# A change to a kernel

A Trainium2 kernel in raw Bass. Each change is traced through the code before it is run; then its result is given, and at the end why.

## The inputs

From the reference program:

~~~python
kernel_name = 'mk_lm_tower_d1_tok_ids256_r4_c5d1f5'
~~~

The reference program's inputs, by name, type and shape:

~~~text
x: int32 [2, 2048]
L0_tok_a_n: float32 [50257, 64]
L0_tok_b_n: float32 [50257, 64]
L0_tok_rule_transform: float32 [100, 64, 64]
L0_tok_token_rules: int32 [50257]
L0_tok_proj_w: float32 [64, 64]
L0_tok_proj_b: float32 [64]
L0_attn_key_matrices: float32 [8, 64, 64]
L0_attn_query_matrices: float32 [8, 64, 64]
L0_attn_value_in_matrices: float32 [8, 64, 64]
L0_attn_value_out_matrices: float32 [8, 64, 64]
L0_ffn_Wq_pk: float32 [64, 512]
L0_ffn_pk_keys: float32 [2, 64, 8, 32]
L0_ffn_Wq: float32 [64, 512]
L0_ffn_keys_table: float32 [32768, 64]
L0_ffn_values_table: float32 [32768, 64]
L0_ffn_Wo: float32 [512, 64]
~~~

## The kernel

This version passes the check below. Parts that the changes do not touch are left out, as marked.

~~~python
import math
from contextlib import ExitStack
import numpy as np
import concourse.bass as bass
from concourse import mybir
F32 = mybir.dt.float32
BF16 = mybir.dt.bfloat16
I32 = mybir.dt.int32
U32 = mybir.dt.uint32
ALU = mybir.AluOpType
ACT = mybir.ActivationFunctionType
AX = mybir.AxisListType.X
P = 128
BANK = 512
BLK = BANK // P
EPS = 1e-5
LOWEST = -3.0e38
TOPK = 16
RSQRT_SEED = 0x5F3759DF
ROUND = 1.5 * 2.0**23
def two_pi_parts():
    c1 = np.float32(6.28125)
    c2 = np.float32(np.floor((2 * math.pi - float(c1)) * 2.0**26) / 2.0**26)
    c3 = np.float32(2 * math.pi - float(c1) - float(c2))
    return float(c1), float(c2), float(c3)
def staircase():
    runs, at = [], 0
    for a in range(TOPK):
        n = TOPK // (a + 1)
        if runs and runs[-1][2] == n:
            runs[-1][1] += 1
        else:
            runs.append([a, 1, n, at])
        at += n
    return runs, at
def lm_block(nc, x, a_n, b_n, rule_transform, token_rules, proj_w, proj_b, key_m, query_m, vin_m,
             vout_m, wq_pk, pk_keys, wq, keys_table, values_table, wo, out):
    NB, S = x.shape
    T = S // P
    VOCAB, D = a_n.shape
    H = key_m.shape[0]
    PAIRS = H // 2
    NRULES = rule_transform.shape[0]
    RC = NRULES // 2
    MG = 5
    RG = RC // MG
    NKEYS = pk_keys.shape[1]
    ROWS = keys_table.shape[0]
    HROWS = ROWS // H
    NP = 2 * H
    RUNS, NC = staircase()
    SLOTS = 4
    EQH = 2
    LEAD = 3
    RING = LEAD + 1
    GT = 4
    CODE = 2 * ROWS
    assert CODE * NC < 2**24
    RS = RG // 5
    assert LEAD == 3 and T > 2 * LEAD
    assert H == 8 and RG == 5 * RS and H // EQH == 4
    assert D == 64 and NKEYS == D and NRULES % (2 * MG) == 0
    kv_table = nc.dram_tensor("kv_table", [ROWS, 2 * D], F32, kind="Internal").ap()
    plan = [("embed", 0), ("rows", 0)]
    rows_beside = lambda t: 0 < t and t + 1 < T
    def plan_front(t):
        if t < T:
            if (t + 1) % GT == 0 and t + 1 < T:
                plan.append(("embed", (t + 1) // GT))
            plan.append(("front", t))
    for t in range(LEAD):
        plan_front(t)
        plan.append(("choice", t))
        if t == 0:
            plan.append(("rows", 1))
    for t in range(T):
        if t:
            plan.append(("back", t - 1))
        plan_front(t + LEAD)
    plan.append(("back", T - 1))
    def choice_beside(att, t, head):
        if head % 2 == 0 and att == 2 and t + LEAD < T:
            return t + LEAD, head // 2
        if head % 2 == 0 and (att == 1 and t > LEAD or att == 2 and t == T - LEAD):
            return (t - 1 if att == 1 else T - 1), H // 2 + head // 2
    heads_at = {}
    for t in range(T):
        if t == 0:
            places = ([("front", 1, h) for h in (5, 7)] + [("front", 2, h) for h in (1, 2, 4, 6)] +
                      [("front", 3, h) for h in (1, 3)])
        elif t == 1:
            places = [("back", 0, h) for h in (0, 1, 3, 5)] + [("front", 4, h) for h in (1, 3, 5, 7)]
        elif t + LEAD < T:
            places = ([("back", t - 1, h) for h in (1, 3, 5, 7)] +
                      [("front", t + LEAD, h) for h in (1, 3, 5, 7)])
        elif t < T - 1:
            places = [("back", t - 1, h) for h in range(H)]
        else:
            places = [("back", t - 1, h) for h in (1, 3, 5, 7)] + [("back", t, h) for h in (3, 3, 5, 5)]
        for h in range(H):
            heads_at.setdefault(places[h], []).append((t, h))
    order = [(1 if what == "front" else 2, t) for what, t in plan if what in ("front", "back")]
    n_chunks = lambda t: (t + BLK) // BLK
    first_chunk, first_head, CHUNKS = {}, {}, 0
    for n, at in enumerate(order):
        first_chunk[at], first_head[at] = CHUNKS, n * H
        CHUNKS += H * n_chunks(at[1])
    with ExitStack() as ctx:
        def sb(name, shape, dt=F32):
            return ctx.enter_context(nc.sbuf_tensor(name, shape, dt))
        def sem(name):
            return ctx.enter_context(nc.semaphore(name))
# ... lines 113 to 126 left out
        A = sb("A", [P, NP * NKEYS])
        Wq = sb("Wq", [P, H * D])
        projT = sb("projT", [P, 2 * D])
        projb = sb("projb", [P, 1])
        ident = sb("ident", [P, P])
# ... lines 132 to 144 left out
        h1 = sb("h1", [P, RING, D])
        stats = sb("stats", [P, 6])
        meanvar = sb("meanvar", [P, 2])
        rs = sb("rs", [P, 4])
        xd = sb("xd", [P, 2, D])
        x2T = sb("x2T", [P, P])
        qT2 = sb("qT2", [P, RING, PAIRS, P])
        q1 = sb("q1", [P, H, P])
        q2 = sb("q2", [P, H, P])
        work = sb("work", [P, EQH * TOPK * NC])
# ... lines 155 to 165 left out
        G = sb("G", [P, SLOTS, TOPK, 2 * D])
# ... lines 167 to 175 left out
        bank = [ctx.enter_context(nc.psum_tensor(f"bank{i}", [P, BANK], F32)) for i in range(8)]
        SB, TB, VB, FB = bank[0:4], bank[4], bank[5:7], bank[7]
# ... lines 178 to 191 left out
        s_fT = sem("fourier_transposed"); s_fTs = sem("fourier_transposed_in_sbuf")
# ... lines 193 to 202 left out
        s_x2 = sem("x2_ready"); s_x2T = sem("x2_transposed"); s_x2Ts = sem("x2T_in_sbuf")
        s_sim = sem("pk_scores"); s_sims = sem("pk_scores_in_sbuf")
        s_q2 = sem("q2"); s_q2s = sem("q2_in_sbuf")
        s_fd = sem("final_less_max"); s_fe = sem("final_exp")
        s_row = sem("rows_chosen")
# ... lines 208 to 212 left out
        with nc.Block() as setup:
            @setup.sync
            def _(sp):
                def load(dst, src):
                    sp.dma_start(dst, src).then_inc(s_wload, 16)
# ... lines 218 to 235 left out
                def step(ins):
                    steps[0] += 1
                    ins.then_inc(s_pool, 1)
                    pool.wait_ge(s_pool, steps[0])
# ... lines 240 to 255 left out
            @setup.scalar
            def _(act):
                act.wait_ge(s_wload, 16 * 11)
                act.wait_ge(s_rules, 32)
                act.dma_start(kv_table[:, 0:D], keys_table).then_inc(s_table, 16)
                act.dma_start(kv_table[:, D:2 * D], values_table).then_inc(s_table, 16)
                act.wait_ge(s_wT, 1)
                act.wait_ge(s_zero, 1)
                for dst, src in ((KT, SB[0]), (QT, SB[1]), (VinT, SB[2])):
                    nc.scalar.copy(dst, src[0:D, :])
# ... lines 266 to 272 left out
                last.then_inc(s_wTs, 1)
                act.wait_ge(s_wP, 1)
                nc.scalar.copy(M1[0:D, :], SB[0][0:D, :])
                nc.scalar.copy(WX1[0:D, :, 0:D], SB[1][0:D, :].rearrange("p (n e) -> p n e", e=D))
# ... lines 277 to 279 left out
            @setup.tensor
            def _(pe):
                pe.wait_ge(s_wload, 16 * 11)
                pe.wait_ge(s_const, 1)
                i64 = ident[0:D, 0:D]
                for n in range(H):
# ... lines 286 to 289 left out
                for c in range(4):
                    nc.tensor.transpose(SB[3][:, c * D:(c + 1) * D], rawWpk[:, c * P:(c + 1) * P], i64)
                    nc.tensor.transpose(SB[3][:, 256 + c * D:256 + (c + 1) * D], rawPk[:, c * P:(c + 1) * P], i64)
                nc.tensor.transpose(TB[0:D, 0:D], rawProj[:, 0:D], i64).then_inc(s_wT, 1)
                pe.wait_ge(s_wTs, 1)
                for n in range(H):
                    c = slice(n * D, (n + 1) * D)
# ... lines 297 to 301 left out
                last.then_inc(s_wP, 1)
                pe.wait_ge(s_wPs, 1)
                pe.wait_ge(s_rules, 32)
            @setup.vector
            def _(dve):
                for zero in (M1[D:P, :], A[D:P, :], Wq[D:P, :], projT[D:P, :], fT[D:P, :], q1[:], q2[:], WX1[:], WX2[:]):
                    last = nc.vector.memset(zero, 0.0)
                last.then_inc(s_cleared, 1)
                dve.wait_ge(s_cleared, 1)
                nc.vector.memset(WX1[D:D + 1, :, D:D + 1], 1.0)
                nc.vector.memset(WX2[D:D + 1, :, D:D + 1], 1.0)
                nc.vector.memset(pkD, 0.0).then_inc(s_zero, 1)
                nc.vector.memset(x1[:, :, D:D + 1], 1.0)
                nc.vector.memset(v2[:, :, :, D:D + 1], 1.0)
        def batch(b):
            with nc.Block() as block:
                @block.sync
                def _(sp):
                    x_tiles = x.rearrange("b (t p) -> b p t", p=P)
                    out_tiles = out.rearrange("b (t p) e -> b t p e", p=P)
                    with nc.allow_non_contiguous_dma(reason="one id for each partition"):
                        sp.dma_start(ids[:], x_tiles[bass.ds(b, 1), :, :].rearrange("o p t -> p (o t)")).then_inc(s_ids, 16)
                    for t in range(T):
                        sp.wait_ge(s_h, order.index((2, t)) + 1)
                        sp.dma_start(out_tiles[bass.ds(b, 1), t, :, :].rearrange("o p e -> p (o e)"),
                                     obuf[:, t % 2, :]).then_inc(s_out[t % 2], 16)
                    for n in range(2):
                        sp.wait_ge(s_out[n], 16 * T // 2)
                @block.gpsimd
                def _(pool):
                    def embedding(g):
                        if g >= 2:
                            pool.wait_ge(s_fT, GT * (g - 1))
                        for j in range(GT):
                            t = g * GT + j
                            at = bass.IndirectOffsetOnAxis(ap=ids[:, t:t + 1].bitcast(U32), axis=0)
                            e = g % 2
                            pool.indirect_dma_start(e_a[:, e, j, :], None, a_n, at).then_inc(s_emb[e], 16)
                            pool.indirect_dma_start(e_b[:, e, j, :], None, b_n, at).then_inc(s_emb[e], 16)
                            pool.indirect_dma_start(rule_i[:, e, j:j + 1], None, token_rules.unsqueeze(1), at).then_inc(s_emb[e], 16)
                    pool.wait_ge(s_ids, 16)
                    embedding(0)
                    embedding(1)
                    pool.wait_ge(s_table, 32)
                    for t in range(T):
                        g = (t + LEAD + 1) // GT
                        if (t + LEAD + 1) % GT == 0 and 2 <= g < T // GT:
                            embedding(g)
                        pool.wait_ge(s_row, t + 1)
                        for h in range(H):
                            n = t * H + h
# ... lines 353 to 366 left out
                def _(act):
                    def attention(att, t):
                        g0, n0, n = first_chunk[att, t], first_head[att, t], n_chunks(t)
                        widths = [min(BLK, t + 1 - BLK * c) * P for c in range(n)]
                        total = H * n
                        def copy_probsT(k):
                            g, width = g0 + k, widths[k % n]
                            act.wait_ge(s_tr, g + 1)
                            if g >= 2:
                                act.wait_ge(s_pv, g - 1)
                            nc.scalar.copy(probsT[:, g % 2, 0:width], TB[:, 0:width]).then_inc(s_pt, 1)
                        def copy_zT(h):
                            act.wait_ge(s_pv, g0 + (h + 1) * n)
                            if n0 + h >= 2:
                                act.wait_ge(s_y, n0 + h - 1)
                            nc.scalar.copy(zT[:, h % 2, :], VB[h % 2][0:D + 1, 0:P]).then_inc(s_zTs, 1)
                        def new_keys(k):
                            if att == 2 and k < total and k % (2 * n) == 0:
                                copy_pair(t, k // (2 * n), g0 + k)
                        for k in range(min(4, total)):
                            new_keys(k)
                        for k in range(total + 2):
                            if n > 1 and 1 <= k <= total:
                                copy_probsT(k - 1)
                            if k < total:
                                h, c, g = k // n, k % n, g0 + k
                                if c == 0:
                                    beside(att, t, h)
                                    act.wait_ge(s_max, n0 + h + 1)
                                if g >= 4:
                                    act.wait_ge(s_tr, g - 3)
                                nc.scalar.activation(probs[:, g % 4, 0:widths[c]], SB[g % 4][:, 0:widths[c]], ACT.Exp,
                                                     bias=nmax[:, h:h + 1]).then_inc(s_exp, 1)
                            if n == 1 and 1 <= k <= total:
                                copy_probsT(k - 1)
                            new_keys(k + 4)
                            if k >= 2 and (k - 1) % n == 0:
                                copy_zT((k - 1) // n - 1)
                    def copy_pair(t, c, g):
                        act.wait_ge(s_comb, t * H + 2 * c + 2)
                        hs = slice(2 * c, 2 * c + 2)
                        nc.scalar.copy(k_rows[:, c * P:(c + 1) * P].rearrange("p (h f) -> p h f", f=D),
                                       kv[:, hs, 0:D]).then_inc(s_ks, 1)
                        nc.scalar.copy(v2[:, t, hs, 0:D], kv[:, hs, D:2 * D]).then_inc(s_vs, 1)
                        act.wait_ge(s_kT, t * PAIRS + c + 1)
                        nc.scalar.copy(k2T[:, c, t * P:(t + 1) * P], SB[g % 4][:, 0:P]).then_inc(s_kTs, 1)
                    def embed(g):
                        act.wait_ge(s_angle, g + 1)
                        nc.scalar.activation(trig[:, 2:4, :, :], trig[:, 2:4, :, :], ACT.Sin).then_inc(s_trig, 1)
                    def row_step(t, step):
                        done = t + 1
                        if step == 0:
                            act.wait_ge(s_fT, done)
                            nc.scalar.copy(fT[0:D, :], FB[0:D, 0:P]).then_inc(s_fTs, 1)
                        elif step == 1:
                            act.wait_ge(s_base, done)
                            if t:
                                act.wait_ge(s_mask, t * RG)
                            nc.scalar.activation(base2[:], FB[:, P:2 * P], ACT.Identity, bias=projb[:, 0:1])
                            nc.scalar.activation(rule_row[:], FB[:, 2 * P:3 * P], ACT.Identity,
                                                 bias=half[:, 0:1]).then_inc(s_bases, 1)
                        elif step == 7:
                            act.wait_ge(s_ruled, done * RG)
                            nc.scalar.copy(hT[:], FB[0:D, 0:P]).then_inc(s_hTs, 1)
                    def rows_end(t):
                        act.wait_ge(s_xT, t + 1)
                        nc.scalar.copy(x1T[:, t * P:(t + 1) * P], FB[:, 2 * P:3 * P]).then_inc(s_xTs, 1)
                    def choice_step(t, step):
                        if step == 4:
                            act.wait_ge(s_fd, t + 1)
                            w = weight[:, t % RING, :, :]
                            nc.scalar.activation(w, w, ACT.Exp).then_inc(s_fe, 1)
                    def beside(att, t, h):
                        if att == 1 and rows_beside(t):
                            row_step(t + 1, h)
                        if att == 2 and h == 7 and t + LEAD < T:
                            choice_step(t + LEAD, 4)
                    def front(t):
                        done = t + 1
                        act.wait_ge(s_q1, done)
                        for r in range(2):
                            rows = slice(r * D, (r + 1) * D)
                            last = nc.scalar.copy(q1[rows, r:H:2, :], FB[rows, :].rearrange("p (c q) -> p c q", q=P))
                        last.then_inc(s_q1s, 1)
                        attention(1, t)
                        if rows_beside(t):
                            rows_end(t + 1)
                        act.wait_ge(s_x2T, done)
                        nc.scalar.copy(x2T[:], FB[:, 0:P]).then_inc(s_x2Ts, 1)
                        act.wait_ge(s_sim, done)
                        if t:
                            act.wait_ge(s_row, t)
                        for n in range(2):
                            last = nc.scalar.copy(work[:, n * BANK:(n + 1) * BANK], SB[n][:, :])
                        last.then_inc(s_sims, 1)
                        act.wait_ge(s_q2, done)
                        nc.scalar.mul(qT2[:, t % RING, :, :], FB[:, :].rearrange("p (c q) -> p c q", q=P),
                                      float(D) ** -0.5).then_inc(s_q2s, 1)
                    def back(t):
                        act.wait_ge(s_q2s, t + 1)
                        for r in range(2):
                            rows = slice(r * D, (r + 1) * D)
                            last = nc.scalar.copy(q2[rows, r:H:2, :], qT2[rows, t % RING, :, :])
                        last.then_inc(s_q2p, 1)
                        attention(2, t)
                    for what, t in plan:
                        if what == "embed":
                            embed(t)
                        elif what == "rows":
                            for step in range(H):
                                row_step(t, step)
                            rows_end(t)
                        elif what == "choice":
                            for step in range(H):
                                choice_step(t, step)
                        elif what == "front":
                            front(t)
                        elif what == "back":
                            back(t)
                @block.tensor
                def _(pe):
                    def attention(att, t):
                        g0, n0, n = first_chunk[att, t], first_head[att, t], n_chunks(t)
                        blocks = [min(BLK, t + 1 - BLK * c) for c in range(n)]
                        total = H * n
                        def scores(k):
                            h, c, g = k // n, k % n, g0 + k
                            if g >= 4:
                                pe.wait_ge(s_exp, g - 3)
                            if att == 2 and k % (2 * n) == 0:
                                pair = h // 2
                                pe.wait_ge(s_ks, t * PAIRS + pair + 1)
                                nc.tensor.transpose(SB[g % 4][:, 0:P], k_rows[:, pair * P:(pair + 1) * P],
                                                    ident[:]).then_inc(s_kT, 1)
                                pe.wait_ge(s_vs, t * PAIRS + pair + 1)
                                pe.wait_ge(s_kTs, t * PAIRS + pair + 1)
                            keys = slice(c * BANK, c * BANK + blocks[c] * P)
                            q = (q1 if att == 1 else q2)[:, h, :]
                            k_all = x1T[:, keys] if att == 1 else k2T[:, h // 2, keys]
                            diagonal = c == n - 1
                            last = nc.tensor.matmul(SB[g % 4][:, 0:blocks[c] * P], q, k_all, start=True, stop=not diagonal)
                            if diagonal:
                                last = nc.tensor.matmul(SB[g % 4][:, (blocks[c] - 1) * P:blocks[c] * P], ident_bf[:],
                                                        mask[:], start=False, stop=True)
                            last.then_inc(s_qk, 1)
                        def transposes(k):
                            g = g0 + k
                            pe.wait_ge(s_exp, g + 1)
                            if g >= 1:
                                pe.wait_ge(s_pt, g)
                            for j in range(blocks[k % n]):
                                last = nc.tensor.transpose(TB[:, j * P:(j + 1) * P],
                                                           probs[:, g % 4, j * P:(j + 1) * P], ident[:])
                            last.then_inc(s_tr, 1)
                        def weigh_values(k):
                            h, c, g = k // n, k % n, g0 + k
                            pe.wait_ge(s_pt, g + 1)
                            if c == 0 and n0 + h >= 2:
                                pe.wait_ge(s_acc, n0 + h - 1)
                            for j in range(blocks[c]):
                                at = c * BLK + j
                                v = x1[:, at, :] if att == 1 else v2[:, at, h, :]
                                last = nc.tensor.matmul(VB[h % 2][0:D + 1, 0:P], v, probsT[:, g % 2, j * P:(j + 1) * P],
                                                        start=at == 0, stop=at == t)
                            last.then_inc(s_pv, 1)
                        def project(h):
                            pe.wait_ge(s_zTs, n0 + h + 1)
                            nc.tensor.matmul(VB[h % 2][:, 0:D + 1], zT[:, h % 2, :], (WX1 if att == 1 else WX2)[:, h, :],
                                             start=True, stop=True).then_inc(s_y, 1)
                        for k in range(min(4, total)):
                            scores(k)
                        for k in range(total + 2):
                            values_first = n > 1 and k % n == 0
                            if values_first and k:
                                weigh_values(k - 1)
                            if k < total:
                                if k % n == 0 and att == 1 and rows_beside(t):
                                    row_step(t + 1, k // n)
                                transposes(k)
                            if k + 4 < total:
                                scores(k + 4)
                            if 1 <= k <= total and not values_first:
                                weigh_values(k - 1)
                            if k >= 2 and (k - 1) % n == 0:
                                project((k - 1) // n - 1)
                        pe.wait_ge(s_h, order.index((att, t)) + 1)
                    def row_step(t, step):
                        done = t + 1
                        if step == 0:
                            if t % GT == 0:
                                pe.wait_ge(s_four, t // GT + 1)
                            nc.tensor.transpose(FB[0:D, 0:P], e_a[:, t // GT % 2, t % GT, :], ident[:]).then_inc(s_fT, 1)
                        elif step == 1:
                            pe.wait_ge(s_fTs, done)
                            nc.tensor.matmul(FB[:, P:2 * P], projT[:], fT[:], start=True, stop=True)
                            nc.tensor.matmul(FB[:, 2 * P:3 * P], rule_of[:, t:t + 1].to_broadcast([P, P]), ident[:],
                                             start=True, stop=True).then_inc(s_base, 1)
                        elif step < 7:
                            for g in range((step - 2) * RS, (step - 1) * RS):
                                pe.wait_ge(s_mask, t * RG + g + 1)
                                for j in range(MG):
                                    c = g * MG + j
                                    last = nc.tensor.matmul(FB[0:D, 0:P], rules[:, c, :], masked[:, g % 2, j, :],
                                                            start=c == 0, stop=c == RC - 1)
                                last.then_inc(s_ruled, 1)
                        elif step == 7:
                            pe.wait_ge(s_hTs, done)
                            nc.tensor.transpose(FB[:, P:P + D], hT[:], ident[0:D, 0:D]).then_inc(s_h0, 1)
                    def rows_end(t):
                        pe.wait_ge(s_xd, t + 1)
                        nc.tensor.transpose(FB[:, 2 * P:3 * P], xd[:].rearrange("p r f -> p (r f)"), ident[:]).then_inc(s_xT, 1)
                        pe.wait_ge(s_xTs, t + 1)
                    def front(t):
                        done = t + 1
                        for c in range(PAIRS):
                            last = nc.tensor.matmul(FB[:, c * P:(c + 1) * P], M1[:, c * P:(c + 1) * P],
                                                    x1T[:, t * P:(t + 1) * P], start=True, stop=True)
                        last.then_inc(s_q1, 1)
                        pe.wait_ge(s_q1s, done)
                        attention(1, t)
                        if rows_beside(t):
                            rows_end(t + 1)
                        pe.wait_ge(s_x2, done)
                        nc.tensor.transpose(FB[:, 0:P], xd[:].rearrange("p r f -> p (r f)"), ident[:]).then_inc(s_x2T, 1)
                        pe.wait_ge(s_x2Ts, done)
                        for n in range(2):
                            last = nc.tensor.matmul(SB[n][:, :], x2T[:], A[:, n * BANK:(n + 1) * BANK], start=True, stop=True)
                        last.then_inc(s_sim, 1)
                        for c in range(PAIRS):
                            last = nc.tensor.matmul(FB[:, c * P:(c + 1) * P], Wq[:, c * P:(c + 1) * P], x2T[:],
                                                    start=True, stop=True)
                        last.then_inc(s_q2, 1)
                        pe.wait_ge(s_sims, done)
                        pe.wait_ge(s_q2s, done)
                    def back(t):
                        pe.wait_ge(s_q2p, t + 1)
                        attention(2, t)
                    for what, t in plan:
                        if what == "rows":
                            for step in range(H):
                                row_step(t, step)
                            rows_end(t)
                        elif what == "front":
                            front(t)
                        elif what == "back":
                            back(t)
                @block.vector
                def _(dve):
                    steps = [0]
                    def link(ins):
                        steps[0] += 1
                        ins.then_inc(s_dve, 1)
                        dve.wait_ge(s_dve, steps[0])
                    V = nc.vector
                    def divide_ids():
# ... lines 622 to 624 left out
                        hi, lo = float(VOCAB // 256 * 256), float(VOCAB % 256)
                        dve.wait_ge(s_ids, 16)
                        link(V.tensor_copy(f, ids[:]))
                        link(V.tensor_scalar(r0, f, inv, None, ALU.mult))
# ... lines 629 to 636 left out
                    def embed(g):
# ... lines 638 to 646 left out
                        link(V.scalar_tensor_tensor(cs, sn, -1.0, sn, ALU.mult, ALU.max))
                        V.tensor_scalar(cs, cs, -1.0, math.pi / 2, ALU.mult, ALU.add).then_inc(s_angle, 1)
                        dve.wait_ge(s_trig, g + 1)
                        dve.wait_ge(s_emb[g % 2], 16 * 3 * GT * (g // 2 + 1))
                        a, bb = e_a[:, g % 2, :, :], e_b[:, g % 2, :, :]
                        V.tensor_tensor(a, a, cs, ALU.mult)
                        link(V.tensor_tensor(bb, bb, sn, ALU.mult))
                        V.tensor_copy(rule_of[:, g * GT:(g + 1) * GT], rule_i[:, g % 2, :])
                        V.tensor_tensor(a, a, bb, ALU.add).then_inc(s_four, 1)
                    def layernorm_scale(src):
                        v, y, u = rs[:, 0:1], rs[:, 1:2], rs[:, 2:3]
                        link(V.bn_stats(stats[:], src))
                        link(V.bn_aggr(meanvar[:], stats[:]))
                        link(V.tensor_scalar(v, meanvar[:, 1:2], EPS, None, ALU.add))
                        link(V.tensor_scalar(u.bitcast(I32), v.bitcast(I32), 1, None, ALU.logical_shift_right))
                        link(V.tensor_scalar(y.bitcast(I32), u.bitcast(I32), -1.0, float(RSQRT_SEED), ALU.mult, ALU.add))
                        for _ in range(3):
                            link(V.tensor_scalar(u, y, y, v, ALU.mult, ALU.mult))
                            link(V.tensor_scalar(u, u, -0.5, 1.5, ALU.mult, ALU.add))
                            link(V.tensor_tensor(y, y, u, ALU.mult))
                    def combine_at(stage, tile, place):
                        for t, h in heads_at.get((stage, tile, place), ()):
                            n = t * H + h
                            slot = n % SLOTS
                            uses = len(range(slot, T * H, SLOTS))
                            if t:
                                dve.wait_ge(s_ks, (t - 1) * PAIRS + h // 2 + 1)
                                dve.wait_ge(s_vs, (t - 1) * PAIRS + h // 2 + 1)
                            dve.wait_ge(s_g[slot], 256 * (n // SLOTS + 1))
                            w = weight[:, t % RING, h, :].unsqueeze(2).to_broadcast([P, TOPK, 2 * D])
                            rows = G[:, slot, :, :]
                            link(V.tensor_tensor(rows, rows, w, ALU.mult))
                            last = V.tensor_reduce(kv[:, h, :], rows.rearrange("p r f -> p f r"), AX, ALU.add)
                            last.then_inc(s_comb, 1)
                    def attention(att, t):
                        g0, n0, n = first_chunk[att, t], first_head[att, t], n_chunks(t)
                        widths = [min(BLK, t + 1 - BLK * c) * P for c in range(n)]
                        before, total = (h0[:], h1[:, t % RING, :]) if att == 1 else (h1[:, t % RING, :], obuf[:, t % 2, :])
                        def add(h):
                            dve.wait_ge(s_y, n0 + h + 1)
                            y = VB[h % 2]
                            link(V.reciprocal(rec[:, h % 2:h % 2 + 1], y[:, D:D + 1]))
                            last = V.scalar_tensor_tensor(total, y[:, 0:D], rec[:, h % 2:h % 2 + 1],
                                                          total if h else before, ALU.mult, ALU.add)
                            last.then_inc(s_acc, 1)
                            dve.wait_ge(s_acc, n0 + h + 1)
                        for h in range(H + 2):
                            if h < H:
                                for c in range(n):
                                    g = g0 + h * n + c
                                    dve.wait_ge(s_qk, g + 1)
                                    dst = nmax[:, h:h + 1] if n == 1 else mx[:, h % 2, c:c + 1]
                                    last = V.tensor_reduce(dst, SB[g % 4][:, 0:widths[c]], AX, ALU.max, negate=n == 1)
                                if n > 1:
                                    link(last)
                                    last = V.tensor_reduce(nmax[:, h:h + 1], mx[:, h % 2, 0:n], AX, ALU.max, negate=True)
                                last.then_inc(s_max, 1)
                            if att == 1 and rows_beside(t) and h <= H:
                                row_step(t + 1, h)
                            if h < H and choice_beside(att, t, h):
                                choice_step(*choice_beside(att, t, h))
                            combine_at("front" if att == 1 else "back", t, h)
                            if h >= 2:
                                add(h - 2)
                        nc.vector.sem_inc(s_h, 1)
                    def top8(values, largest, index, rank, n):
                        ranks = slice(rank, rank + 8)
                        for j in range(n):
                            last = V.max(largest[:, j, ranks], values[:, j, :])
                        link(last)
                        for j in range(n):
                            last = V.max_index(index[:, j, ranks], largest[:, j, ranks], values[:, j, :])
                        if rank + 8 < TOPK:
                            for j in range(n):
                                last = V.match_replace(values[:, j, :], largest[:, j, ranks], values[:, j, :], LOWEST)
                        link(last)
                    def row_step(t, step):
                        done = t + 1
                        if 1 <= step < 6:
                            dve.wait_ge(s_bases, done)
                            for g in range((step - 1) * RS, step * RS):
                                if t * RG + g >= 2:
                                    dve.wait_ge(s_ruled, t * RG + g - 1)
                                for j in range(MG):
                                    last = V.scalar_tensor_tensor(masked[:, g % 2, j, :], rule_row[:],
                                                                  2.0 * (g * MG + j), base2[:], ALU.is_equal, ALU.mult)
                                last.then_inc(s_mask, 1)
                        elif step == 8:
                            dve.wait_ge(s_h0, done)
                            link(V.tensor_copy(h0[:], FB[:, P:P + D]))
                            layernorm_scale(h0[:])
                            V.tensor_scalar(xd[:], h0[:].unsqueeze(1).to_broadcast([P, 2, D]), meanvar[:, 0:1],
                                            rs[:, 1:2], ALU.subtract, ALU.mult)
                            V.tensor_scalar(x1[:, t, 0:D], h0[:], meanvar[:, 0:1], rs[:, 1:2],
                                            ALU.subtract, ALU.mult).then_inc(s_xd, 1)
                    def front(t):
                        attention(1, t)
                        h = h1[:, t % RING, :]
                        layernorm_scale(h)
                        if rows_beside(t):
                            dve.wait_ge(s_xT, t + 2)
                        V.tensor_scalar(xd[:], h.unsqueeze(1).to_broadcast([P, 2, D]), meanvar[:, 0:1], rs[:, 1:2],
                                        ALU.subtract, ALU.mult).then_inc(s_x2, 1)
                    def choice_step(t, step):
                        done = t + 1
                        w = weight[:, t % RING, :, :]
                        if step == 0:
                            dve.wait_ge(s_sims, done)
                            top8(scores_pk, sv, si, 0, NP)
                        elif step == 1:
                            top8(scores_pk, sv, si, 8, NP)
                            s0, s1, i0, i1 = sv[:, 0:H, :], sv[:, H:NP, :], si[:, 0:H, :], si[:, H:NP, :]
                            link(V.scalar_tensor_tensor(jrow[:], i1, float(NKEYS), head_row[:], ALU.mult, ALU.add))
                            for a, rows, n, at in RUNS:
                                for dst, left, right in ((cand, s0, s1), (cand_row, i0, jrow)):
                                    if rows == 1:
                                        o, l, r = (dst[:, :, at:at + n], left[:, :, a:a + 1].to_broadcast([P, H, n]),
                                                   right[:, :, 0:n])
                                    else:
                                        shape = [P, H, rows, n]
                                        o = dst[:, :, at:at + rows * n].rearrange("p h (a b) -> p h a b", b=n)
                                        l = left[:, :, a:a + rows].unsqueeze(3).to_broadcast(shape)
                                        r = right[:, :, 0:n].unsqueeze(2).to_broadcast(shape)
                                    last = V.tensor_tensor(o, l, r, ALU.add)
                            link(last)
                            link(V.tensor_tensor(cand_row[:], cand_row[:], place[:].unsqueeze(1).to_broadcast([P, H, NC]),
                                                 ALU.add))
                        elif step == 2:
                            top8(cand, fv, fpos, 0, H)
                        elif step == 3:
                            top8(cand, fv, fpos, 8, H)
                            V.tensor_tensor(w, fv[:], fv[:, :, 0:1].to_broadcast([P, H, TOPK]), ALU.subtract).then_inc(s_fd, 1)
                            link(V.tensor_scalar(fcode[:], fpos[:], float(CODE), None, ALU.mult))
                        else:
                            hs = slice((step - 4) * EQH, (step - 3) * EQH)
                            far = work[:].rearrange("p (h r c) -> p h r c", h=EQH, c=NC)
                            shape = [P, EQH, TOPK, NC]
                            link(V.tensor_tensor(far, cand_row[:, hs, :].unsqueeze(2).to_broadcast(shape),
                                                 fcode[:, hs, :].unsqueeze(3).to_broadcast(shape), ALU.subtract))
                            link(V.tensor_reduce(fcode[:, hs, :], far, AX, ALU.min, apply_absolute_value=True))
                        if step == 7:
                            dve.wait_ge(s_fe, done)
                            link(V.tensor_reduce(wsum[:], w, AX, ALU.add))
                            link(V.reciprocal(wsum[:], wsum[:]))
                            link(V.tensor_tensor(w, w, wsum[:].unsqueeze(2).to_broadcast([P, H, TOPK]), ALU.mult))
                            V.tensor_copy(row_u[:, t % RING, :], fcode[:].rearrange("p h r -> p (h r)")).then_inc(s_row, 1)
                    def back(t):
                        if t >= 2:
                            dve.wait_ge(s_out[t % 2], 16 * (t // 2))
                        attention(2, t)
                    divide_ids()
                    for what, t in plan:
                        if what == "embed":
                            embed(t)
                        elif what == "rows":
                            for step in range(H + 1):
                                row_step(t, step)
                        elif what == "choice":
                            for step in range(H):
                                choice_step(t, step)
                        elif what == "front":
                            front(t)
                        elif what == "back":
                            back(t)
        with nc.Fori(0, NB) as b:
            batch(b)
            nc.all_engine_barrier(sems_to_clear=batch_sems)
_INS = ["x", "L0_tok_a_n", "L0_tok_b_n", "L0_tok_rule_transform", "L0_tok_token_rules", "L0_tok_proj_w",
        "L0_tok_proj_b", "L0_attn_key_matrices", "L0_attn_query_matrices", "L0_attn_value_in_matrices",
        "L0_attn_value_out_matrices", "L0_ffn_Wq_pk", "L0_ffn_pk_keys", "L0_ffn_Wq", "L0_ffn_keys_table",
        "L0_ffn_values_table", "L0_ffn_Wo"]
def kernel(**inputs):
    import numpy as _np
# ... lines 820 to 824 left out
    for name in _INS:
        a = _np.ascontiguousarray(inputs[name])
        arrays[f"in_{name}"] = a
        args.append(nc.dram_tensor(f"in_{name}", a.shape, _mybir.dt.from_np(a.dtype), kind="ExternalInput").ap())
    b, s = inputs["x"].shape
    out = nc.dram_tensor("out_rows", (b, s, inputs["L0_tok_a_n"].shape[1]), _mybir.dt.float32, kind="ExternalOutput").ap()
# ... lines 831 to 834 left out
~~~

## The check

Each version is built for the chip and then run in the instruction-level simulator with its race detector on. The run must end, and the outputs must be finite and agree with the reference within bounds. A version can fail by a data race, a semaphore race, a deadlock, NaN or inf, wrong values, a read of memory that it has not written, or a refusal by the build. The simulator fills memory that was never written with NaN and refuses most reads of bytes that still belong to an earlier tile.

## Change 1, to the kernel above

~~~diff
--- before.py
+++ after.py
@@ -70,6 +70,7 @@
             plan.append(("front", t))
     for t in range(LEAD):
         plan_front(t)
+        plan.append(("queries", t))
         plan.append(("choice", t))
         if t == 0:
             plan.append(("rows", 1))
@@ -78,9 +79,10 @@
             plan.append(("back", t - 1))
         plan_front(t + LEAD)
     plan.append(("back", T - 1))
+    queries_beside = lambda att, t, head: att == 2 and t + LEAD < T and head < 5
     def choice_beside(att, t, head):
-        if head % 2 == 0 and att == 2 and t + LEAD < T:
-            return t + LEAD, head // 2
+        if head >= 4 and att == 2 and t + LEAD < T:
+            return t + LEAD, head - 4
         if head % 2 == 0 and (att == 1 and t > LEAD or att == 2 and t == T - LEAD):
             return (t - 1 if att == 1 else T - 1), H // 2 + head // 2
     heads_at = {}
@@ -91,7 +93,7 @@
         elif t == 1:
             places = [("back", 0, h) for h in (0, 1, 3, 5)] + [("front", 4, h) for h in (1, 3, 5, 7)]
         elif t + LEAD < T:
-            places = ([("back", t - 1, h) for h in (1, 3, 5, 7)] +
+            places = ([("back", t - 1, h) for h in (1, 2, 3, 5)] +
                       [("front", t + LEAD, h) for h in (1, 3, 5, 7)])
         elif t < T - 1:
             places = [("back", t - 1, h) for h in range(H)]
@@ -439,8 +441,10 @@
                     def beside(att, t, h):
                         if att == 1 and rows_beside(t):
                             row_step(t + 1, h)
-                        if att == 2 and h == 7 and t + LEAD < T:
-                            choice_step(t + LEAD, 4)
+                        if queries_beside(att, t, h):
+                            query_step(t + LEAD, h)
+                        if h == 1 and choice_beside(att, t, 0) and choice_beside(att, t, 0)[1] == 4:
+                            choice_step(choice_beside(att, t, 0)[0], 4)
                     def front(t):
                         done = t + 1
                         act.wait_ge(s_q1, done)
@@ -451,17 +455,20 @@
                         attention(1, t)
                         if rows_beside(t):
                             rows_end(t + 1)
-                        act.wait_ge(s_x2T, done)
-                        nc.scalar.copy(x2T[:], FB[:, 0:P]).then_inc(s_x2Ts, 1)
-                        act.wait_ge(s_sim, done)
-                        if t:
-                            act.wait_ge(s_row, t)
-                        for n in range(2):
-                            last = nc.scalar.copy(work[:, n * BANK:(n + 1) * BANK], SB[n][:, :])
-                        last.then_inc(s_sims, 1)
-                        act.wait_ge(s_q2, done)
-                        nc.scalar.mul(qT2[:, t % RING, :, :], FB[:, :].rearrange("p (c q) -> p c q", q=P),
-                                      float(D) ** -0.5).then_inc(s_q2s, 1)
+                    def query_step(t, step):
+                        if step == 1:
+                            act.wait_ge(s_x2T, t + 1)
+                            nc.scalar.copy(x2T[:], FB[:, 0:P]).then_inc(s_x2Ts, 1)
+                        elif step in (2, 3):
+                            part = step - 2
+                            act.wait_ge(s_sim, 2 * t + part + 1)
+                            if t:
+                                act.wait_ge(s_row, t)
+                            nc.scalar.copy(work[:, part * BANK:(part + 1) * BANK], FB[:, :]).then_inc(s_sims, 1)
+                        elif step == 4:
+                            act.wait_ge(s_q2, t + 1)
+                            nc.scalar.mul(qT2[:, t % RING, :, :], FB[:, :].rearrange("p (c q) -> p c q", q=P),
+                                          float(D) ** -0.5).then_inc(s_q2s, 1)
                     def back(t):
                         act.wait_ge(s_q2s, t + 1)
                         for r in range(2):
@@ -479,6 +486,9 @@
                         elif what == "choice":
                             for step in range(H):
                                 choice_step(t, step)
+                        elif what == "queries":
+                            for step in range(5):
+                                query_step(t, step)
                         elif what == "front":
                             front(t)
                         elif what == "back":
@@ -542,6 +552,8 @@
                             if k < total:
                                 if k % n == 0 and att == 1 and rows_beside(t):
                                     row_step(t + 1, k // n)
+                                if k % n == 0 and queries_beside(att, t, k // n):
+                                    query_step(t + LEAD, k // n)
                                 transposes(k)
                             if k + 4 < total:
                                 scores(k + 4)
@@ -553,6 +565,8 @@
                     def row_step(t, step):
                         done = t + 1
                         if step == 0:
+                            if t == 1:
+                                pe.wait_ge(s_q2s, t)
                             if t % GT == 0:
                                 pe.wait_ge(s_four, t // GT + 1)
                             nc.tensor.transpose(FB[0:D, 0:P], e_a[:, t // GT % 2, t % GT, :], ident[:]).then_inc(s_fT, 1)
@@ -578,6 +592,8 @@
                         pe.wait_ge(s_xTs, t + 1)
                     def front(t):
                         done = t + 1
+                        if t:
+                            pe.wait_ge(s_q2s, t)
                         for c in range(PAIRS):
                             last = nc.tensor.matmul(FB[:, c * P:(c + 1) * P], M1[:, c * P:(c + 1) * P],
                                                     x1T[:, t * P:(t + 1) * P], start=True, stop=True)
@@ -586,18 +602,24 @@
                         attention(1, t)
                         if rows_beside(t):
                             rows_end(t + 1)
-                        pe.wait_ge(s_x2, done)
-                        nc.tensor.transpose(FB[:, 0:P], xd[:].rearrange("p r f -> p (r f)"), ident[:]).then_inc(s_x2T, 1)
-                        pe.wait_ge(s_x2Ts, done)
-                        for n in range(2):
-                            last = nc.tensor.matmul(SB[n][:, :], x2T[:], A[:, n * BANK:(n + 1) * BANK], start=True, stop=True)
-                        last.then_inc(s_sim, 1)
-                        for c in range(PAIRS):
-                            last = nc.tensor.matmul(FB[:, c * P:(c + 1) * P], Wq[:, c * P:(c + 1) * P], x2T[:],
-                                                    start=True, stop=True)
-                        last.then_inc(s_q2, 1)
-                        pe.wait_ge(s_sims, done)
-                        pe.wait_ge(s_q2s, done)
+                    def query_step(t, step):
+                        if step == 1:
+                            pe.wait_ge(s_x2, t + 1)
+                            nc.tensor.transpose(FB[:, 0:P], xd[:].rearrange("p r f -> p (r f)"), ident[:]).then_inc(s_x2T, 1)
+                        elif step in (2, 3):
+                            part = step - 2
+                            if part == 0:
+                                pe.wait_ge(s_x2Ts, t + 1)
+                            else:
+                                pe.wait_ge(s_sims, 2 * t + 1)
+                            nc.tensor.matmul(FB[:, :], x2T[:], A[:, part * BANK:(part + 1) * BANK],
+                                             start=True, stop=True).then_inc(s_sim, 1)
+                        elif step == 4:
+                            pe.wait_ge(s_sims, 2 * t + 2)
+                            for c in range(PAIRS):
+                                last = nc.tensor.matmul(FB[:, c * P:(c + 1) * P], Wq[:, c * P:(c + 1) * P], x2T[:],
+                                                        start=True, stop=True)
+                            last.then_inc(s_q2, 1)
                     def back(t):
                         pe.wait_ge(s_q2p, t + 1)
                         attention(2, t)
@@ -606,6 +628,9 @@
                             for step in range(H):
                                 row_step(t, step)
                             rows_end(t)
+                        elif what == "queries":
+                            for step in range(5):
+                                query_step(t, step)
                         elif what == "front":
                             front(t)
                         elif what == "back":
@@ -701,13 +726,15 @@
                                     link(last)
                                     last = V.tensor_reduce(nmax[:, h:h + 1], mx[:, h % 2, 0:n], AX, ALU.max, negate=True)
                                 last.then_inc(s_max, 1)
+                            if h >= 2:
+                                add(h - 2)
                             if att == 1 and rows_beside(t) and h <= H:
                                 row_step(t + 1, h)
+                            if queries_beside(att, t, h):
+                                query_step(t + LEAD, h)
                             if h < H and choice_beside(att, t, h):
                                 choice_step(*choice_beside(att, t, h))
                             combine_at("front" if att == 1 else "back", t, h)
-                            if h >= 2:
-                                add(h - 2)
                         nc.vector.sem_inc(s_h, 1)
                     def top8(values, largest, index, rank, n):
                         ranks = slice(rank, rank + 8)
@@ -741,17 +768,19 @@
                                             ALU.subtract, ALU.mult).then_inc(s_xd, 1)
                     def front(t):
                         attention(1, t)
-                        h = h1[:, t % RING, :]
-                        layernorm_scale(h)
-                        if rows_beside(t):
-                            dve.wait_ge(s_xT, t + 2)
-                        V.tensor_scalar(xd[:], h.unsqueeze(1).to_broadcast([P, 2, D]), meanvar[:, 0:1], rs[:, 1:2],
-                                        ALU.subtract, ALU.mult).then_inc(s_x2, 1)
+                    def query_step(t, step):
+                        if step == 0:
+                            h = h1[:, t % RING, :]
+                            layernorm_scale(h)
+                            if rows_beside(t):
+                                dve.wait_ge(s_xT, t + 2)
+                            V.tensor_scalar(xd[:], h.unsqueeze(1).to_broadcast([P, 2, D]), meanvar[:, 0:1], rs[:, 1:2],
+                                            ALU.subtract, ALU.mult).then_inc(s_x2, 1)
                     def choice_step(t, step):
                         done = t + 1
                         w = weight[:, t % RING, :, :]
                         if step == 0:
-                            dve.wait_ge(s_sims, done)
+                            dve.wait_ge(s_sims, 2 * done)
                             top8(scores_pk, sv, si, 0, NP)
                         elif step == 1:
                             top8(scores_pk, sv, si, 8, NP)
@@ -804,6 +833,9 @@
                         elif what == "choice":
                             for step in range(H):
                                 choice_step(t, step)
+                        elif what == "queries":
+                            for step in range(5):
+                                query_step(t, step)
                         elif what == "front":
                             front(t)
                         elif what == "back":
~~~

### Trace

1. The diff, hunk by hunk.
- Plan: ("queries", t) goes between front and choice for t = 0..2.
- `queries_beside` is new. `choice_beside` puts choice steps 0..3 at heads 4..7 of back(t).
- `heads_at`: places in back(t-1) become (1, 2, 3, 5); touches kv, G, s_ks, s_g.
- ACT `beside`: adds query_step; the weight exp moves to head 1 of the next attention (s_fd, s_fe).
- ACT front tail becomes query_step: x2T, work, qT2, bank FB; s_x2Ts, s_sims (now two per tile), s_q2s.
- PE attention calls query_step before transposes. PE row_step(1, 0) and front(t) wait on s_q2s.
- PE front tail becomes query_step; scores go to FB instead of SB[0], SB[1]; s_sim is two per tile.
- DVE: `add(h - 2)` moves ahead of row, query, choice and combine work. Layernorm and xd move to query step 0. Choice waits `2 * done`.
- Each engine's plan loop handles "queries".

2. Coverage. The order is front0, queries0, choice0, rows1, front1, queries1, choice1, front2, queries2, choice2, front3, back0, front4, back1, and so on. Queries 3 run in back(0), since `t + LEAD` = 3, at heads 0..4. Choice 3 runs steps 0..3 at heads 4..7 of back(0), then steps 4..7 at heads 0, 2, 4, 6 of front(4), where `att == 1 and t > LEAD` holds. The last tile, T-1, has queries and steps 0..3 in back(T-4), and steps 4..7 in back(T-3) through `t == T - LEAD`. front(3) returns None, and choice 2 was explicit in the plan. Every tile gets every step once.

3. FB inside a query. PE step 1 transposes xd into FB; ACT copies it and raises s_x2Ts. PE step 2 waits `s_x2Ts, t + 1` and writes the whole bank. ACT waits `2 * t + part + 1`, that is 2t+1, copies, and raises s_sims to 2t+1. PE step 3 waits for 2t+1; ACT waits for s_sim 2t+2 and raises s_sims to 2t+2. PE step 4 waits for 2t+2 and writes four disjoint column ranges; ACT waits for s_q2. For t = 3 the counts are 7, 7, 8, 8. Each engine increment sits on the matmul or copy itself, which the Trainium skill on PSUM requires for completion. PE and ACT never use the bank together.

4. FB at the edges. Can a later writer hit FB while ACT reads q2? The removed PE wait on s_q2s went with front's tail. Its replacements are `pe.wait_ge(s_q2s, t)` in front(t) and, since rows(1) comes before front(1), the wait in row_step(1, 0). Those are the only next users within a batch; the row steps beside a front follow that front's wait. Before a query, rows_end made PE wait on s_xTs, and DVE's FB read of h0 precedes s_xd. Where no rows ran beside (tiles 0 and T-1), `pe.wait_ge(s_q1s, done)` covers ACT's last read. In attention(2) nothing else touches FB: `row_step` needs att == 1. Closed.

5. The removed PE wait on s_sims guarded SB[0], SB[1]. Those banks no longer hold pk scores, and score banks are guarded by `s_exp, g - 3`; exp itself follows s_max, so both readers are finished. The ordinary wait suffices.

6. xd. The query write for t waits `s_xT, t + 2` when rows ran beside. For T-1, the previous xd read is query T-2's transpose; DVE's choice(T-2, 0) waited for `2 * done` on s_sims, which follows that transpose. Row step 8 in front(t+1) is likewise after choice(t, 0) of the query's tile. For tile 0, DVE's score waits in front(0) follow PE's end of rows(0). Ordered both ways.

7. h1 and layernorm. Back(0) updates h1[0] from head 2 on; query 3 reads h1[3], finished in front(3) with `dve.wait_ge(s_acc, ...)`. Front(4) writes h1[0] only after back(0). stats, meanvar and rs are used by DVE alone; each result is linked before it is read, and linked `add` instructions lie between row step 8 and the next layernorm.

8. x2T, qT2, work. ACT's new x2T follows its earlier wait on s_q2 for the preceding tile. In back(0), qT2 slot 3 is written while q2 was copied from slot 0; in back(1) slot 0 is written, last read by ACT in back(0). Work: step 2 in back(t) waits s_row >= t+3. Choice t+2 ends at head 6 of front(t+3), ahead of back(t); for t = 0, choice 2 is in the plan. No overwrite and no circular wait there. DVE's top8 waits for both halves, 8 increments for tile 3.

9. Deadlock, attention(2) with n = 1. DVE head 0 posts s_x2. PE and ACT step 1 are at head 1. PE step h depends on ACT step h-1, and ACT step h on PE step h, issued before PE's transposes(h). DVE at head 4 waits for s_sims 2(t'+1) from ACT step 3, before exp 3; max 3 was already posted. With n = 4, PE reaches query step h at k = 4h after transposes of head h-1, needing maxima up to h-1 only. No edge points back.

10. Does the earlier `add(h - 2)` block? For n = 1, project(h-2) is at PE k = h, after transposes(h), which need exp h and hence max h. DVE posts `last.then_inc(s_max, 1)` first. In front, PE row_step(h) precedes it and needs masks from DVE iteration h-1, already issued. Weighing head h-1 needs acc of head h-3, done at iteration h-1. For n > 1 project is at k = (h-1)n+1, needing only head h-1. At h = 8 and 9, PE needs nothing new from DVE; row step 8 is needed only by rows_end. It closes.

11. Mask waits. DVE row_step s may wait on `s_ruled` from PE head s. PE reaches there for n = 1 after weighing s-2, which needs acc s-4, and after exp s-1. Both exist before row_step in iteration s.

12. combine_at. Tile t head 1 now comes at place 2 and head 2 at place 3 of back(t-1). Head 2 waits for pair 1 of tile t-1. ACT copies pair 1 at k = 2n-4 or in the opening loop, so no later than head 1 when n = 4. Its s_kT wait is met by PE scores(2n) at the same k, for n = 4 after PE's query step 1, which waits for DVE's s_x2. Tile t heads 0..7 all finish in back(t-1) and front(t+3), before back(t). s_row for tile t comes in front(t+1), earlier too. The gather lines are left out, but the order of heads is unchanged.

13. Weight exp. For tile 3, DVE posts s_fd at head 7 of back(0); ACT runs exp at head 1 of front(4); DVE waits s_fe at head 6. Tile T-1 uses back(T-3). For `att == 2 and t + LEAD < T`, choice_beside at head 0 gives None, so the exp is not run twice. Weight slot (t+3)%4, written in back(t), was last read for tile t-1, combined earlier.

14. Operands: FB is [128, 512] fp32, A's slices are 512 wide, and the matmul fills exactly one bank. No buffer is added. The s_sims and s_sim totals are 2T with one incrementing engine each. The batch_sems list is left out; no new semaphore exists.

15. Weighing: every moved access found an ordering wait, and no cycle appeared. The riskiest access is the reuse of FB after the query's last ACT read, closed by `pe.wait_ge(s_q2s, t)` in front and its twin in row_step(1, 0). The forecast is a pass.

Verdict before the run: it passes the check (chance of passing: 88 in 100).

### Result

The version passed the check.

## Why change 1 passed

A near version failed with a data race:

~~~text
PsumBankConflict: PSUM bank conflict (core 0): Activation READ(bank7) and the earlier PE WRITE(bank7) both use PSUM bank 7, partitions 0-31, and nothing orders them: the earlier instruction is PE instruction #160 and engine Activation is only synchronized with PE instructions through #159.
Prior Instruction I-11944 :  PE Matmult out=[dt.float32@bank7_set:[[512, 64], [1, 128]]] in=[dt.float32@ident_set:[[128, 128], [1, 128]], dt.float32@e_a_set+64:[[512, 128], [1, 64]]] start_tensor_calc=True stop_tensor_calc=True is_transpose=True tile_size=(128, 64) tile_position=(0, 0)  update:S[fourier_transposed]++1
[cut]
~~~

From that version to this one:

~~~diff
--- before.py
+++ after.py
@@ -566,4 +566,6 @@
                         done = t + 1
                         if step == 0:
+                            if t == 1:
+                                pe.wait_ge(s_q2s, t)
                             if t % GT == 0:
                                 pe.wait_ge(s_four, t // GT + 1)
~~~

The tightest place is the reuse of `FB` (bank 7) after a query. ACT's last read there is the `nc.scalar.mul(qT2...)` of query step 4. The old front tail ended with `pe.wait_ge(s_q2s, done)`, which held PE until that read was over; the change removes it.

For most tiles the next PE writer of `FB` is a front, held by `pe.wait_ge(s_q2s, t)`. The plan also has queries 0, choice 0, rows 1, front 1, and PE does nothing for choice. So `row_step(1, 0)` writes `FB` before front 1 can wait. The wait on `s_four` does not help, as `t % GT` is 1. The guard `if t == 1: pe.wait_ge(s_q2s, t)` covers it.

The near version lacks those two lines. Its message names PE #160, a transpose of `e_a_set+64` (column block 1, tile 1) into bank 7 that updates `fourier_transposed`: `row_step(1, 0)`. ACT is synchronized only through #159, likely the last `Wq` matmul, which raises `s_q2`. The read is likely the `nc.scalar.mul`.

The deciding rule comes from the message and from the PSUM page of the Trainium skill: two engines on one bank and quadrant must be ordered. That page gives a hardware error and wrong read data for such a collision; the near version on a chip is not run.

The trace in hindsight. The forecast was right. Step 4 decided it: it asked who writes `FB` after the q2 read and found both guards, the one in `row_step(1, 0)` included.

One detail in step 12 is false: "s_row for tile t comes in front(t+1)". For tile 2, which is in the changed branch, front 3 gets no choice step, and `s_row` comes from the explicit ("choice", 2) before front 3, as step 2 had it. The ordering claim survives, since that is earlier still.

Step 7 is false where it says "Back(0) updates h1[0] from head 2 on". For `att == 2` the pair `before, total` is `h1` and `obuf`, so `add` in back(0) only reads `h1[:, 0, :]`, for head 0, and writes `obuf`. The conclusion holds, since query 3 uses slot 3 and front(4) writes slot 0 after back(0).

Step 8 takes `scores_pk` to lie in `work`, whose definition is left out. Step 12 rests its gather order on left-out lines, and step 14 notes that the `batch_sems` list is left out. The pass settles the simulator side of these doubts.

To carry over. When a wait that closed a phase on a shared PSUM bank is moved to the start of the next phase, list in plan order every phase that can write the bank next, the one-off prologue phases included, and for each find a wait in it, or a wait or barrier ahead of it, that covers the last read.
